# A change to a kernel

A Trainium2 kernel in raw Bass. Each change is traced through the code before it is run; then its result is given, and at the end why.

## The inputs

From the reference program:

~~~python
kernel_name = 'mk_macaron_d1_jaxref_r8_10ed35'
~~~

The reference program's inputs, by name, type and shape:

~~~text
L0_attn_x: float32 [8, 512, 128]
L0_attn_ln_w: float32 [128]
L0_attn_ln_b: float32 [128]
L0_attn_tmk: float32 [128]
L0_attn_tmv: float32 [128]
L0_attn_tmr: float32 [128]
L0_attn_decay_w: float32 [128]
L0_attn_Wk: float32 [128, 128]
L0_attn_Wv: float32 [128, 128]
L0_attn_Wr: float32 [128, 128]
L0_attn_Wo: float32 [128, 128]
L0_ffn_wf: float32 [128, 128]
L0_ffn_uf: float32 [128, 128]
L0_ffn_bf: float32 [128]
L0_ffn_wi: float32 [128, 128]
L0_ffn_ui: float32 [128, 128]
L0_ffn_bi: float32 [128]
L0_ffn_wc: float32 [128, 128]
L0_ffn_uc: float32 [128, 128]
L0_ffn_bc: float32 [128]
L0_ffn_wo: float32 [128, 128]
L0_ffn_uo: float32 [128, 128]
L0_ffn_bo: float32 [128]
L0_ffn_in_c: float32 [128]
~~~

## The kernel

This version passes the check below. Lines that stand in the diff are not repeated here, as marked.

~~~python
from contextlib import ExitStack
import concourse.bass as bass
from concourse import mybir
F32 = mybir.dt.float32
F32R = mybir.dt.float32r
ALU = mybir.AluOpType
ACT = mybir.ActivationFunctionType
P = 128
T = 8
N = 512
NT = N // P
# ... lines 12 to 20 stand in the diff
            return ctx.enter_context(nc.sbuf_tensor(name, shape, dt))
# ... lines 22 to 35 stand in the diff
        minus_half = sb("minus_half", [P, NT])
        bn = sb("bn", [P, 3, 2, NT, 6])
        mv = sb("mv", [P, 3, 2, NT, 2])
        sc = sb("sc", [P, 3, 2, 8, NT])
        y_rows = sb("y_rows", [P, 2, NT, P])
        x_hi, x_lo = sb("x_hi", [P, T, N], F32R), sb("x_lo", [P, T, N], F32R)
# ... lines 42 to 48 stand in the diff
        a = sb("a", [P, N])
        a_hi, a_lo = sb("a_hi", [P, 2, N + 2], F32R), sb("a_lo", [P, 2, N + 2], F32R)
        k_sb, kv, s_sb = sb("k_sb", [P, N]), sb("kv", [P, N]), sb("s_sb", [P, N])
# ... lines 52 to 61 stand in the diff
                S[name] = sem(name)
            return S[name]
        V = {n: v_cols[:, i:i + 1] for i, n in enumerate(VECTORS)}
        gate_bias = [V["bi"], V["bc"], V["bf"]]
        gate_fn = [ACT.Sigmoid, ACT.Tanh, ACT.Sigmoid]
        def wait(eng, name, value):
            if isinstance(value, int) and value <= 0:
                return
            eng.wait_ge(s(name), value)
        def run_slots(eng, slot, first, loop_from, loop_to, last):
            for i in range(first, loop_from):
                slot(i, i % 2)
            if loop_to > loop_from:
                assert (loop_to - loop_from) % 2 == 0 and loop_from % 2 == 0
                if LOOPS:
                    with eng.Fori(loop_from, loop_to - 1, 2) as i:
                        slot(i, 0)
                        slot(i + 1, 1)
                else:
                    for i in range(loop_from, loop_to):
                        slot(i, i % 2)
            for i in range(loop_to, last):
                slot(i, i % 2)
        def flat(tile):
            return tile.rearrange("p n d -> p (n d)")
        block = ctx.enter_context(nc.Block())
        def load_weights(eng, group):
            eng.dma_start(w_t[:, 4 * group:4 * group + 4], weights[:, 4 * group:4 * group + 4]).then_inc(s(f"w{group}_loaded"), 16)
        @block.sync
        def _(sp):
            sp.dma_start(X[:, 0], x[0]).then_inc(s("x0_loaded"), 16)
            load_weights(sp, 0)
            sp.dma_start(X[:, 1], x[1]).then_inc(s("x1_loaded"), 16)
# ... lines 95 to 112 stand in the diff
                                        scale=sc[:, ln, par, scale_at, n:n + 1], bias=sc[:, ln, par, bias_at, n:n + 1])
                i.then_inc(s(done), 1)
            act.wait_ge(s("v_loaded"), 16)
            sc_e.activation(decay[:], V["decay_w"], ACT.Sigmoid).then_inc(s("decay_ready"), 1)
            act.wait_ge(s("w1_loaded"), 16)
            sc_e.activation(flat(wc_hi[:]), flat(w_t[:, 4:8]), ACT.Copy).then_inc(s("wc_hi"), 1)
            def y0(t, par):
                if isinstance(t, int) and t >= T:
                    return
                wait(act, "sc0", t + 1)
                wait(act, "t0", t - 1)
                normalise(y_rows[:, par], X[:, t], 0, par, 1, 3, "y0")
            def hi0(t, par):
                if isinstance(t, int) and t >= T:
                    return
                wait(act, "t0", t + 1)
                sc_e.activation(x_hi[:, t], ps_t[:], ACT.Copy).then_inc(s("x0_hi"), 1)
            y0(0, 0)
            hi0(0, 0)
            y0(1, 1)
            def slot0(t, par):
                for hf in range(2):
                    cols = slice(hf * HALF, (hf + 1) * HALF)
                    for g in range(GATES):
                        wait(act, f"gate1_mm{hf}", GATES * t + g + 1)
# ... lines 138 to 153 stand in the diff
                normalise(z_rows[:, par], x1[:, par], 1, par, 1, 3, "z1")
            def a1(t, par):
# ... lines 156 to 181 stand in the diff
                    wait(act, "kv", t)
                    sc_e.activation(k_sb[:], ps_k[:], ACT.Copy).then_inc(s("k"), 1)
                if before:
                    wait(act, "sc2", tp + 1)
                    wait(act, "t2", tp - 1)
                    normalise(y_rows[:, qpar], X[:, tp], 2, qpar, 1, 3, "y2")
                if now:
# ... lines 189 to 196 stand in the diff
                    sc_e.activation(x_hi[:, qpar], ps_t[:], ACT.Copy).then_inc(s("x2_hi"), 1)
                if nxt:
                    z1(t + 1, qpar)
                    a1(t + 1, qpar)
                if before:
                    for g in range(GATES):
                        wait(act, "gate2_mm", GATES * tp + g + 1)
# ... lines 204 to 223 stand in the diff
            def chain(ops, own, t, done_at):
                for n, op in enumerate(ops):
                    i = op()
                    if n + 1 in done_at:
                        i.then_inc(s(done_at[n + 1]), 1)
                        if n + 1 < len(ops):
                            wait(pool, done_at[n + 1], t + 1)
                    else:
                        i.then_inc(s(own), 1)
                        wait(pool, own, (len(ops) - len(done_at)) * t + n + 1 - sum(d <= n for d in done_at))
            def scalars(ln, t, par, own, done, used):
                mean, var = mv[:, ln, par, :, 0], mv[:, ln, par, :, 1]
                q = [sc[:, ln, par, i] for i in range(8)]
                wait(pool, used, t - 1)
                by, plus = (1.0 + EPS, EPS * EPS) if ln == 1 else (1.0, EPS)
                ops = [
                    lambda: g_e.tensor_scalar(q[0], var, by, plus, ALU.mult, ALU.add),
                    lambda: g_e.tensor_tensor(q[1], q[0], minus_half[:], ALU.pow),
                    lambda: g_e.tensor_scalar(q[2], mean, -1.0, 0.0, ALU.mult, ALU.add),
                    lambda: g_e.tensor_tensor(q[3], q[2], q[1], ALU.mult),
                ]
                if ln == 1:
                    ops += [
                        lambda: g_e.tensor_scalar(q[4], var, 1.0, EPS, ALU.mult, ALU.add),
                        lambda: g_e.tensor_tensor(q[7], q[4], minus_half[:], ALU.pow),
                        lambda: g_e.tensor_tensor(q[6], q[2], q[7], ALU.mult),
                        lambda: g_e.tensor_scalar(q[5], q[7], 1.0, 1.0, ALU.mult, ALU.add),
                    ]
                chain(ops, own, t, {4: done, 8: "sc1b"} if ln == 1 else {4: done})
            def sc0(t, par):
                if isinstance(t, int) and t >= T:
# ... lines 255 to 261 stand in the diff
                    j = t - 1
                    for prev in range(2):
                        i = g_e.tensor_scalar(mix[:, 2 * j + prev], w_t[:, 8 + j], tm_cols[:, 2 * j + prev:2 * j + prev + 1],
                                              0.0, ALU.mult, ALU.add)
                    if j == 2:
                        i.then_inc(s("mix_ready"), 1)
                if t == 5:
                    g_e.tensor_scalar(flat(mix_hi[:]), flat(mix[:]), 1.0, 0.0, ALU.mult, ALU.add).then_inc(s("mix_hi"), 1)
                if t == 6:
                    pool.wait_ge(s("mix_hi"), 1)
                    g_e.tensor_tensor(flat(mix_lo[:]), flat(mix[:]), flat(mix_hi[:]).bitcast(F32), ALU.subtract).then_inc(s("mix_lo"), 1)
            pool.wait_ge(s("w2_loaded"), 16)
            pool.wait_ge(s("tm_ready"), 1)
            def slot0(t, par):
                if t == 5:
                    pool.wait_ge(s("mix_ready"), 1)
                for hf in range(2):
                    cols = slice(hf * HALF, (hf + 1) * HALF)
                    wait(pool, f"gate1_{hf}", GATES * t + 2)
# ... lines 281 to 292 stand in the diff
                for n in range(NT):
# ... lines 294 to 312 stand in the diff
                    scalars(2, tp, qpar, "own2", "sc2", "y2")
                if nxt:
# ... lines 315 to 331 stand in the diff
            def stats(src, ln, t, par, own, done, used):
                wait(dve, used, t - 1)
                for n in range(NT):
                    i = v_e.bn_stats(bn[:, ln, par, n], src[:, n])
                i.then_inc(s(own), 1)
                wait(dve, own, t + 1)
# ... lines 338 to 343 stand in the diff
                stats(X[:, t], 0, t, par, "bn0", "mv0", "sc0")
            def lo0(t, par):
                if isinstance(t, int) and t >= T:
                    return
                wait(dve, "x0_hi", t + 1)
                v_e.tensor_tensor(x_lo[:, t], ps_t[:], x_hi[:, t].bitcast(F32),
                                  ALU.subtract).then_inc(s("x0_lo"), 1)
            v_e.memset(a_hi[:, :, 0:2].bitcast(F32), 0.0)
            v_e.memset(a_lo[:, :, 0:2].bitcast(F32), 0.0).then_inc(s("pad_ready"), 1)
            dve.wait_ge(s("x0_loaded"), 16)
            stats0(0, 0)
            dve.wait_ge(s("v_loaded"), 16)
            v_e.tensor_copy(c[:], V["in_c"].to_broadcast([P, N])).then_inc(s("c_init"), 1)
            dve.wait_ge(s("c_init"), 1)
            v_e.tensor_copy(c_hi[:], c[:]).then_inc(s("c_init"), 1)
            dve.wait_ge(s("c_init"), 2)
            v_e.tensor_tensor(c_lo[:], c[:], c_hi[:].bitcast(F32), ALU.subtract).then_inc(s("c_init"), 1)
            dve.wait_ge(s("w0_loaded"), 16)
            v_e.tensor_copy(flat(wx_hi[:]), flat(w_t[:, 0:4])).then_inc(s("wx_hi"), 1)
            dve.wait_ge(s("wx_hi"), 1)
            v_e.tensor_tensor(flat(wx_lo[:]), flat(w_t[:, 0:4]), flat(wx_hi[:]).bitcast(F32), ALU.subtract).then_inc(s("wx_ready"), 1)
            dve.wait_ge(s("wc_hi"), 1)
            v_e.tensor_tensor(flat(wc_lo[:]), flat(w_t[:, 4:8]), flat(wc_hi[:]).bitcast(F32), ALU.subtract).then_inc(s("wc_ready"), 1)
            for j, name in enumerate(("tmk", "tmv", "tmr")):
                v_e.tensor_copy(tm_cols[:, 2 * j:2 * j + 1], V[name])
                i = v_e.tensor_scalar(tm_cols[:, 2 * j + 1:2 * j + 2], V[name], -1.0, 1.0, ALU.mult, ALU.add)
            i.then_inc(s("tm_ready"), 1)
            lo0(0, 0)
            dve.wait_ge(s("x1_loaded"), 16)
# ... lines 373 to 401 stand in the diff
                wait(dve, "a", t + 1)
                wait(dve, "r_mm", t - 1)
# ... lines 404 to 419 stand in the diff
                    v_e.tensor_tensor(kv[:], ps_v[:], k_sb[:], ALU.mult).then_inc(s("kv"), 1)
                    wait(dve, "kv", t + 1)
# ... lines 422 to 427 stand in the diff
                    v_e.tensor_tensor(ro[:], ps_o[:], r_sb[:], ALU.mult).then_inc(s("ro"), 1)
                if before:
                    wait(dve, "x2_hi", tp + 1)
                    v_e.tensor_tensor(x_lo[:, qpar], ps_t[:], x_hi[:, qpar].bitcast(F32), ALU.subtract).then_inc(s("x2_lo"), 1)
                if now:
                    wait(dve, "t3", t + 1)
                    wait(dve, "res1", t + 1)
                    v_e.tensor_tensor(flat(X[:, t]), ps_o[:], flat(res[:, par]), ALU.add).then_inc(s("x2"), 1)
                if nxt:
                    split_a(t + 1, qpar)
                if now:
                    wait(dve, "x2", t + 1)
                    stats(X[:, t], 2, t, par, "bn2", "mv2", "sc2")
                if before:
                    wait(dve, "gate2", GATES * (tp + 1))
                    v_e.tensor_tensor(fc[:], gate[:, 2], c[:], ALU.mult).then_inc(s("fc2"), 1)
                    wait(dve, "fc2", tp + 1)
                    wait(dve, "ig2", tp + 1)
                    v_e.tensor_tensor(c[:], fc[:], ig[:], ALU.add).then_inc(s("c2"), 1)
                    wait(dve, "c2", tp + 1)
# ... lines 448 to 474 stand in the diff
            def product3(dst, w_hi, w_lo, r_hi, r_lo, start, stop):
                t_e.matmul(dst, w_hi, r_hi, start=start, stop=False)
                t_e.matmul(dst, w_lo, r_hi, start=False, stop=False)
                return t_e.matmul(dst, w_hi, r_lo, start=False, stop=stop)
            def transpose4(dst, src):
                for n in range(NT):
                    i = t_e.transpose(dst[:, n * P:(n + 1) * P], src[:, n], ident[:])
                return i
            pe.wait_ge(s("ident_ready"), 1)
            def t0(t, par):
                if isinstance(t, int) and t >= T:
                    return
# ... lines 487 to 510 stand in the diff
                    for g in range(GATES):
                        wait(pe, f"gate1_{hf}", GATES * (t - 1) + g + 1 if not isinstance(t, int) or t else 0)
                        dst = ps_half[hf][g][:, :HALF]
                        product3(dst, wx_hi[:, g], wx_lo[:, g], x_hi[:, t, cols], x_lo[:, t, cols], True, False)
# ... lines 515 to 536 stand in the diff
                product3(dst, mix_hi[:, 2 * j], mix_lo[:, 2 * j], a_hi[:, par, row], a_lo[:, par, row], True, False)
                product3(dst, mix_hi[:, 2 * j + 1], mix_lo[:, 2 * j + 1], a_hi[:, par, prev], a_lo[:, par, prev],
                         False, True).then_inc(s(done), 1)
# ... lines 540 to 554 stand in the diff
                    mixed(ps_k[:], 0, par, "k_mm")
                    wait(pe, "kv", t)
                    mixed(ps_v[:], 1, par, "v_mm")
                    wait(pe, "xo2", t - 1)
                    mixed(ps_r[:], 2, par, "r_mm")
                    wait(pe, "scan", t + 1)
                    wait(pe, "x2", t)
# ... lines 562 to 567 stand in the diff
                    for g in range(GATES):
                        wait(pe, "gate2", GATES * (tp - 1) + g + 1 if not isinstance(t, int) or tp else 0)
                        product3(ps_gate[g][:], wc_hi[:, g], wc_lo[:, g], c_hi[:], c_lo[:], True, False)
                if now:
                    wait(pe, "ro", t + 1)
                    transpose4(ps_o, ro.rearrange("p (n d) -> p n d", n=NT)).then_inc(s("t3"), 1)
                if nxt:
                    t1(t + 1, qpar)
                if before:
                    wait(pe, "x2_lo", tp + 1)
# ... lines 578 to 593 stand in the diff
    import numpy as np
    import concourse.bacc as bacc
    from concourse.bass_utils import run_bass_kernel_spmd
    nc = bacc.Bacc("TRN2", target_bir_lowering=False, num_devices=1)
    arrays = {}
    def dram(name, array):
        arrays[name] = np.ascontiguousarray(array)
        return nc.dram_tensor(name, arrays[name].shape, mybir.dt.from_np(arrays[name].dtype), kind="ExternalInput").ap()
    x = dram("x", inputs["L0_attn_x"].reshape(T, NT, P, P).transpose(0, 2, 1, 3))
# ... lines 603 to 608 stand in the diff
~~~

## The check

Each version is built for the chip and then run in the instruction-level simulator with its race detector on. The run must end, and the outputs must be finite and agree with the reference within bounds. A version can fail by a data race, a semaphore race, a deadlock, NaN or inf, wrong values, a read of memory that it has not written, or a refusal by the build. The simulator fills memory that was never written with NaN and refuses most reads of bytes that still belong to an earlier tile.

## Change 1, to the kernel above

~~~diff
--- before.py
+++ after.py
@@ -12,9 +12,9 @@
 HALF = N // 2
 EPS = 1e-5
 WEIGHTS = ["wi", "wc", "wf", "wo", "ui", "uc", "uf", "uo", "Wk", "Wv", "Wr", "Wo"]
-VECTORS = ["bi", "bc", "bf", "in_c", "decay_w", "ln_w", "ln_b", "tmk", "tmv", "tmr"]
+VECTORS = ["bi", "bc", "bf", "bo", "in_c", "decay_w", "ln_w", "ln_b", "tmk", "tmv", "tmr"]
 GATES = 3
-def macaron_kernel(nc, x, out, weights, vectors, bo):
+def macaron_kernel(nc, x, out, weights, vectors):
     ctx = ExitStack()
     with ctx:
         def sb(name, shape, dt=F32):
@@ -22,14 +22,13 @@
         def sem(name):
             return ctx.enter_context(nc.semaphore(name))
         X = sb("X", [P, T, NT, P])
-        XO = sb("XO", [P, T, NT, P])
+        H = sb("H", [P, T, N])
         w_t = sb("w_t", [P, len(WEIGHTS), P])
         wx_hi, wx_lo = sb("wx_hi", [P, 4, P], F32R), sb("wx_lo", [P, 4, P], F32R)
         wc_hi, wc_lo = sb("wc_hi", [P, 4, P], F32R), sb("wc_lo", [P, 4, P], F32R)
         mix = sb("mix", [P, 6, P])
         mix_hi, mix_lo = sb("mix_hi", [P, 6, P], F32R), sb("mix_lo", [P, 6, P], F32R)
         v_cols = sb("v_cols", [P, len(VECTORS)])
-        bo_row, ones_row = sb("bo_row", [1, P]), sb("ones_row", [1, P])
         tm_cols = sb("tm_cols", [P, 6])
         decay = sb("decay", [P, 1])
         ident = sb("ident", [P, P])
@@ -42,7 +41,7 @@
         gate = sb("gate", [P, GATES, N])
         ig, fc, c = sb("ig", [P, N]), sb("fc", [P, N]), sb("c", [P, N])
         c_hi, c_lo = sb("c_hi", [P, N], F32R), sb("c_lo", [P, N], F32R)
-        cuo = sb("cuo", [P, NT, P])
+        cuo = sb("cuo", [P, N])
         x1 = sb("x1", [P, 2, NT, P])
         z_rows = sb("z_rows", [P, 2, NT, P])
         res = sb("res", [P, 2, NT, P])
@@ -52,10 +51,13 @@
         r_sb, ro = sb("r_sb", [P, N]), sb("ro", [P, N])
         bank = [ctx.enter_context(nc.psum_tensor(f"bank{i}", [P, N], F32)) for i in range(8)]
         ps_t = bank[0]
-        ps_xo = bank[1:3]
+        ps_h = bank[1:5]
         ps_half = [bank[2:5], bank[5:8]]
         ps_k, ps_v, ps_r, ps_o = bank[1], bank[2], bank[3], bank[4]
         ps_gate = bank[5:8]
+        ps_last = bank[3], bank[4]
+        ps_out = bank[0], bank[1]
+        LAST = list(range(T - 2, T)) + list(range(T - 2))
         S = {}
         def s(name):
             if name not in S:
@@ -95,18 +97,15 @@
             for t in range(2, T):
                 sp.dma_start(X[:, t], x[t]).then_inc(s("x_loaded"), 16)
             load_weights(sp, 2)
-            def store(t, _):
-                wait(sp, "out_ready", t + 1)
+            for n, t in enumerate(LAST):
+                sp.wait_ge(s("out_ready"), n + 1)
                 sp.dma_start(out[t], X[:, t]).then_inc(s("stored"), 16)
-            for t in range(T):
-                store(t, 0)
             sp.wait_ge(s("stored"), 16 * T)
         @block.scalar
         def _(act):
             sc_e = nc.scalar
             act.dma_start(v_cols[:], vectors).then_inc(s("v_loaded"), 16)
             load_weights(act, 1)
-            act.dma_start(bo_row[:], bo.rearrange("(a n) -> a n", a=1)).then_inc(s("bo_loaded"), 16)
             def normalise(dst, src, ln, par, scale_at, bias_at, done):
                 for n in range(NT):
                     i = sc_e.activation(dst[:, n], src[:, n], ACT.Identity,
@@ -138,16 +137,18 @@
                         wait(act, f"ig1_{hf}" if g < 2 else f"fc1_{hf}", t)
                         sc_e.activation(gate[:, g, cols], ps_half[hf][g][:, :HALF], gate_fn[g],
                                         bias=gate_bias[g]).then_inc(s(f"gate1_{hf}"), 1)
-                    if hf == 0:
-                        hi0(t + 1, 1 - par)
-                y0(t + 2, par)
-            run_slots(act, slot0, 0, 2, T - 2, T)
-            def xo1(t):
-                wait(act, "xo1_mm", t + 1)
-                sc_e.activation(flat(XO[:, t]), ps_xo[t % 2][:], ACT.Copy).then_inc(s("xo1"), 1)
+                    if hf == 0 and isinstance(t, int) and t == 0:
+                        hi0(1, 1)
+                        y0(2, 0)
+                    elif hf == 0:
+                        hi0(t + 2, par)
+                if isinstance(t, int) and t == 0:
+                    hi0(2, 0)
+                y0(t + 3, 1 - par)
+            run_slots(act, slot0, 0, 2, T - 4, T)
             def tanh1(t):
-                wait(act, "hpre1", t)
-                sc_e.activation(flat(XO[:, t]), flat(XO[:, t]), ACT.Tanh).then_inc(s("h1"), 1)
+                wait(act, "h1_mm", t + 1)
+                sc_e.activation(H[:, t], ps_h[t % 4][:], ACT.Tanh, bias=V["bo"]).then_inc(s("h1"), 1)
             def z1(t, par):
                 wait(act, "sc1", t + 1)
                 wait(act, "t1", t - 1)
@@ -156,26 +157,17 @@
                 wait(act, "t1", t + 1)
                 wait(act, "a_lo", t)
                 sc_e.activation(a[:], ps_t[:], ACT.Identity, scale=V["ln_w"], bias=V["ln_b"]).then_inc(s("a"), 1)
-            xo1(0)
-            wait(act, "cuo1_mm", 1)
-            sc_e.activation(flat(cuo[:]), bank[3][:], ACT.Copy).then_inc(s("cuo1"), 1)
-            xo1(1)
-            act.wait_ge(s("hpre1_first"), 1)
-            tanh1(0)
-            xo1(2)
-            xo1(3)
-            tanh1(1)
-            xo1(4)
-            xo1(5)
+            for t in range(5):
+                tanh1(t)
             z1(0, 0)
-            xo1(6)
+            tanh1(5)
             a1(0, 0)
-            xo1(7)
+            tanh1(6)
+            tanh1(7)
             def slot1(t, par):
                 tp, qpar = t - 1, 1 - par
                 now = not (isinstance(t, int) and t >= T)
                 nxt = not (isinstance(t, int) and t + 1 >= T)
-                nxt2 = not (isinstance(t, int) and t + 2 >= T)
                 before = not (isinstance(t, int) and t < 1)
                 if now:
                     wait(act, "k_mm", t + 1)
@@ -189,8 +181,6 @@
                     wait(act, "r_mm", t + 1)
                     wait(act, "ro", t)
                     sc_e.activation(r_sb[:], ps_r[:], ACT.Sigmoid).then_inc(s("r"), 1)
-                if nxt2:
-                    tanh1(t + 2)
                 if before:
                     wait(act, "t2", tp + 1)
                     wait(act, "xo2_mm", tp - 1)
@@ -204,20 +194,23 @@
                         wait(act, "ig2" if g < 2 else "fc2", tp)
                         sc_e.activation(gate[:, g], ps_gate[g][:], gate_fn[g],
                                         bias=gate_bias[g]).then_inc(s("gate2"), 1)
-                    wait(act, "xo2_mm", tp + 1)
-                    sc_e.activation(flat(XO[:, tp]), ps_r[:], ACT.Copy).then_inc(s("xo2"), 1)
+                    if not (isinstance(t, int) and tp >= T - 2):
+                        wait(act, "xo2_mm", tp + 1)
+                        sc_e.activation(H[:, tp], ps_r[:], ACT.Copy).then_inc(s("xo2"), 1)
             run_slots(act, slot1, 0, 2, 6, T + 1)
             wait(act, "cuo2_mm", 1)
-            sc_e.activation(flat(cuo[:]), bank[1][:], ACT.Copy).then_inc(s("cuo2"), 1)
-            for t in range(T):
+            sc_e.activation(cuo[:], bank[5][:], ACT.Copy).then_inc(s("cuo2"), 1)
+            for t in range(T - 2, T):
+                wait(act, "h2_mm", t - T + 3)
+                sc_e.activation(H[:, t], ps_last[t - T + 2][:], ACT.Tanh, bias=V["bo"]).then_inc(s("h2"), 1)
+            for t in range(T - 2):
                 wait(act, f"hpre2_{t % 2}", t // 2 + 1)
-                sc_e.activation(flat(XO[:, t]), flat(XO[:, t]), ACT.Tanh).then_inc(s("h2"), 1)
+                sc_e.activation(H[:, t], H[:, t], ACT.Tanh, bias=V["bo"]).then_inc(s("h2"), 1)
         @block.gpsimd
         def _(pool):
             g_e = nc.gpsimd
             g_e.memset(ident[:], 0.0).then_inc(s("pool_init"), 1)
             g_e.memset(minus_half[:], -0.5).then_inc(s("pool_init"), 1)
-            g_e.memset(ones_row[:], 1.0).then_inc(s("ones_ready"), 1)
             pool.wait_ge(s("pool_init"), 2)
             g_e.affine_select(out=ident[:], in_=ident[:], compare_op=ALU.not_equal, fill=1.0,
                               base=0, pattern=[[-1, P]], channel_multiplier=1).then_inc(s("ident_ready"), 1)
@@ -255,7 +248,7 @@
                     return
                 wait(pool, "mv0", t + 1)
                 scalars(0, t, par, "own0", "sc0", "y0")
-            for t in range(2):
+            for t in range(3):
                 sc0(t, t % 2)
             def mix_part(t):
                 if t in (1, 2, 3):
@@ -281,12 +274,9 @@
                     wait(pool, f"c1_{hf}", t)
                     g_e.tensor_tensor(ig[:, cols], gate[:, 0, cols], gate[:, 1, cols],
                                       ALU.mult).then_inc(s(f"ig1_{hf}"), 1)
-                    if hf == 0:
-                        sc0(t + 2, par)
-                        mix_part(t)
-            run_slots(pool, slot0, 0, 2, T - 2, T)
-            def hpre(t, done):
-                g_e.tensor_tensor(flat(XO[:, t]), flat(XO[:, t]), flat(cuo[:]), ALU.add).then_inc(s(done), 1)
+                sc0(t + 3, 1 - par)
+                mix_part(t)
+            run_slots(pool, slot0, 0, 2, 2, T)
             def res1(t, par):
                 wait(pool, "sc1b", t + 1)
                 wait(pool, "x2", t - 1)
@@ -294,19 +284,12 @@
                     i = g_e.tensor_scalar(res[:, par, n], x1[:, par, n], sc[:, 1, par, 5, n:n + 1],
                                           sc[:, 1, par, 6, n:n + 1], ALU.mult, ALU.add)
                 i.then_inc(s("res1"), 1)
-            wait(pool, "cuo1", 1)
-            wait(pool, "xo1", 2)
-            hpre(1, "hpre1")
             wait(pool, "mv1", 1)
             scalars(1, 0, 0, "own1", "sc1", "z1")
             res1(0, 0)
-            wait(pool, "xo1", 3)
-            hpre(2, "hpre1")
             def slot1(t, par):
                 tp, qpar = t - 1, 1 - par
                 nxt = not (isinstance(t, int) and t + 1 >= T)
-                nxt2 = not (isinstance(t, int) and t + 2 >= T)
-                nxt3 = not (isinstance(t, int) and t + 3 >= T)
                 before = not (isinstance(t, int) and t < 1)
                 if before:
                     wait(pool, "mv2", tp + 1)
@@ -315,17 +298,14 @@
                     wait(pool, "mv1", t + 2)
                     scalars(1, t + 1, qpar, "own1", "sc1", "z1")
                     res1(t + 1, qpar)
-                if nxt3:
-                    wait(pool, "xo1", t + 4)
-                    hpre(t + 3, "hpre1")
                 if before:
                     wait(pool, "gate2", GATES * tp + 2)
                     wait(pool, "c2", tp)
                     g_e.tensor_tensor(ig[:], gate[:, 0], gate[:, 1], ALU.mult).then_inc(s("ig2"), 1)
-            run_slots(pool, slot1, 0, 2, 4, T + 1)
+            run_slots(pool, slot1, 0, 2, 6, T + 1)
             wait(pool, "cuo2", 1)
-            for t in range(0, T, 2):
-                hpre(t, "hpre2_0")
+            for t in (1, 3, 5):
+                g_e.tensor_tensor(H[:, t], H[:, t], cuo[:], ALU.add).then_inc(s("hpre2_1"), 1)
         @block.vector
         def _(dve):
             v_e = nc.vector
@@ -338,6 +318,14 @@
                 for n in range(NT):
                     i = v_e.bn_aggr(mv[:, ln, par, n], bn[:, ln, par, n])
                 i.then_inc(s(done), 1)
+            def bn_part(src, ln, par, n, own):
+                i = v_e.bn_stats(bn[:, ln, par, n], src[:, n])
+                if n == NT - 1:
+                    i.then_inc(s(own), 1)
+            def aggregate_part(ln, par, n, done):
+                i = v_e.bn_aggr(mv[:, ln, par, n], bn[:, ln, par, n])
+                if n == NT - 1:
+                    i.then_inc(s(done), 1)
             def stats0(t, par):
                 if isinstance(t, int) and t >= T:
                     return
@@ -373,29 +361,48 @@
             stats0(1, 1)
             dve.wait_ge(s("x_loaded"), 16 * (T - 2))
             stats0(2, 0)
+            dve.wait_ge(s("sc0"), 2)
+            stats0(3, 1)
             def slot0(t, par):
+                ahead = not (isinstance(t, int) and t + 4 >= T)
                 for hf in range(2):
                     cols = slice(hf * HALF, (hf + 1) * HALF)
+                    def between(n):
+                        if ahead and hf == 0:
+                            bn_part(X[:, t + 4], 0, par, n, "bn0")
+                        elif ahead and n < 2:
+                            aggregate_part(0, par, 2 * n, "mv0")
+                            aggregate_part(0, par, 2 * n + 1, "mv0")
+                    if ahead:
+                        if hf == 0:
+                            wait(dve, "sc0", t + 3)
+                        else:
+                            wait(dve, "bn0", t + 5)
                     wait(dve, f"gate1_{hf}", GATES * (t + 1))
                     v_e.tensor_tensor(fc[:, cols], gate[:, 2, cols], c[:, cols], ALU.mult).then_inc(s(f"fc1_{hf}"), 1)
+                    between(0)
                     wait(dve, f"fc1_{hf}", t + 1)
                     wait(dve, f"ig1_{hf}", t + 1)
                     v_e.tensor_tensor(c[:, cols], fc[:, cols], ig[:, cols], ALU.add).then_inc(s(f"c1_{hf}"), 1)
+                    between(1)
                     wait(dve, f"c1_{hf}", t + 1)
                     v_e.tensor_copy(c_hi[:, cols], c[:, cols]).then_inc(s(f"c1_hi{hf}"), 1)
+                    between(2)
                     wait(dve, f"c1_hi{hf}", t + 1)
                     v_e.tensor_tensor(c_lo[:, cols], c[:, cols], c_hi[:, cols].bitcast(F32),
                                       ALU.subtract).then_inc(s(f"c1_lo{hf}"), 1)
-                    if hf == 0:
-                        lo0(t + 1, 1 - par)
-                stats0(t + 3, 1 - par)
+                    between(3)
+                    if hf == 0 and isinstance(t, int) and t == 0:
+                        lo0(1, 1)
+                lo0(t + 2, par)
             run_slots(dve, slot0, 0, 2, T - 4, T)
             def front1(t, par):
-                wait(dve, "h1", t + 1)
+                wait(dve, "th", t + 1)
                 wait(dve, "res1", t - 1)
                 wait(dve, "z1", t - 1)
-                v_e.scalar_tensor_tensor(out=flat(x1[:, par]), in0=flat(XO[:, t]), scalar=0.5, in1=flat(X[:, t]),
+                v_e.scalar_tensor_tensor(out=flat(x1[:, par]), in0=ps_t[:], scalar=0.5, in1=flat(X[:, t]),
                                          op0=ALU.mult, op1=ALU.add).then_inc(s("x1"), 1)
+            def stats1(t, par):
                 wait(dve, "x1", t + 1)
                 stats(x1[:, par], 1, t, par, "bn1", "mv1", "sc1b")
             def split_a(t, par):
@@ -404,16 +411,16 @@
                 v_e.tensor_copy(a_hi[:, par, 2:], a[:]).then_inc(s("a_hi"), 1)
                 wait(dve, "a_hi", t + 1)
                 v_e.tensor_tensor(a_lo[:, par, 2:], a[:], a_hi[:, par, 2:].bitcast(F32), ALU.subtract).then_inc(s("a_lo"), 1)
-            dve.wait_ge(s("cuo1"), 1)
-            dve.wait_ge(s("xo1"), 1)
-            v_e.tensor_tensor(flat(XO[:, 0]), flat(XO[:, 0]), flat(cuo[:]), ALU.add).then_inc(s("hpre1_first"), 1)
             front1(0, 0)
+            stats1(0, 0)
             def slot1(t, par):
                 tp, qpar = t - 1, 1 - par
                 now = not (isinstance(t, int) and t >= T)
                 nxt = not (isinstance(t, int) and t + 1 >= T)
                 nxt2 = not (isinstance(t, int) and t + 2 >= T)
                 before = not (isinstance(t, int) and t < 1)
+                if nxt2:
+                    front1(t + 2, par)
                 if now:
                     wait(dve, "k", t + 1)
                     wait(dve, "v_mm", t + 1)
@@ -422,6 +429,9 @@
                     wait(dve, "o_mm", t)
                     v_e.tensor_tensor_scan(s_sb[:], decay[:, 0:1].to_broadcast([P, N]), kv[:], 0.0,
                                            ALU.mult, ALU.add).then_inc(s("scan"), 1)
+                if nxt2:
+                    stats1(t + 2, par)
+                if now:
                     wait(dve, "o_mm", t + 1)
                     wait(dve, "r", t + 1)
                     wait(dve, "t3", t)
@@ -448,27 +458,27 @@
                     v_e.tensor_copy(c_hi[:], c[:]).then_inc(s("c2_hi"), 1)
                     wait(dve, "c2_hi", tp + 1)
                     v_e.tensor_tensor(c_lo[:], c[:], c_hi[:].bitcast(F32), ALU.subtract).then_inc(s("c2_lo"), 1)
-                if nxt2:
-                    front1(t + 2, par)
-            dve.wait_ge(s("cuo1_mm"), 1)
+            front1(1, 1)
+            stats1(1, 1)
+            dve.wait_ge(s("h1_mm"), T)
             v_e.tensor_copy(c[:], V["in_c"].to_broadcast([P, N])).then_inc(s("c_init"), 1)
             dve.wait_ge(s("c_init"), 4)
             v_e.tensor_copy(c_hi[:], c[:]).then_inc(s("c_init"), 1)
             dve.wait_ge(s("c_init"), 5)
             v_e.tensor_tensor(c_lo[:], c[:], c_hi[:].bitcast(F32), ALU.subtract).then_inc(s("c_init"), 1)
-            front1(1, 1)
             split_a(0, 0)
             run_slots(dve, slot1, 0, 2, 6, T + 1)
             dve.wait_ge(s("cuo2"), 1)
             def hpre2(t):
-                v_e.tensor_tensor(flat(XO[:, t]), flat(XO[:, t]), flat(cuo[:]), ALU.add).then_inc(s("hpre2_1"), 1)
-            hpre2(1)
-            for t in range(T):
-                if t % 2 == 0 and t + 3 < T:
-                    hpre2(t + 3)
-                wait(dve, "h2", t + 1)
-                v_e.scalar_tensor_tensor(out=flat(X[:, t]), in0=flat(XO[:, t]), scalar=0.5, in1=flat(X[:, t]),
+                v_e.tensor_tensor(H[:, t], H[:, t], cuo[:], ALU.add).then_inc(s("hpre2_0"), 1)
+            hpre2(0)
+            hpre2(2)
+            for n, t in enumerate(LAST):
+                wait(dve, "th2", n + 1)
+                v_e.scalar_tensor_tensor(out=flat(X[:, t]), in0=ps_out[n % 2][:], scalar=0.5, in1=flat(X[:, t]),
                                          op0=ALU.mult, op1=ALU.add).then_inc(s("out_ready"), 1)
+                if n == 1:
+                    hpre2(4)
         @block.tensor
         def _(pe):
             t_e = nc.tensor
@@ -487,24 +497,13 @@
                 wait(pe, "y0", t + 1)
                 wait(pe, "x0_lo", t)
                 transpose4(ps_t, y_rows[:, par]).then_inc(s("t0"), 1)
-            def project_rows(dst, t, done):
-                for n in range(NT):
-                    rows = slice(n * P, (n + 1) * P)
-                    i = product3(dst[:, rows], x_hi[:, t, rows], x_lo[:, t, rows], wx_hi[:, 3], wx_lo[:, 3], True, True)
-                i.then_inc(s(done), 1)
-            def final_c(dst, done):
-                for n in range(NT):
-                    rows = slice(n * P, (n + 1) * P)
-                    product3(dst[:, rows], c_hi[:, rows], c_lo[:, rows], wc_hi[:, 3], wc_lo[:, 3], True, False)
-                    i = t_e.matmul(dst[:, rows], ones_row[:], bo_row[:], start=False, stop=True)
-                i.then_inc(s(done), 1)
             t0(0, 0)
             pe.wait_ge(s("wx_ready"), 1)
             pe.wait_ge(s("wc_ready"), 1)
             pe.wait_ge(s("c_init"), 3)
-            pe.wait_ge(s("ones_ready"), 1)
             def slot0(t, par):
                 wait(pe, "x0_lo", t + 1)
+                first = isinstance(t, int) and t == 0
                 for hf in range(2):
                     cols = slice(hf * HALF, (hf + 1) * HALF)
                     wait(pe, f"c1_lo{hf}", t)
@@ -515,22 +514,38 @@
                         product3(dst, wc_hi[:, g], wc_lo[:, g], c_hi[:, cols], c_lo[:, cols], False, True)\
                             .then_inc(s(f"gate1_mm{hf}"), 1)
                     if hf == 0:
-                        t0(t + 1, 1 - par)
+                        t0(1, 1) if first else t0(t + 2, par)
+                if first:
+                    t0(2, 0)
             run_slots(pe, slot0, 0, 2, T - 2, T)
-            def xo1(t):
-                wait(pe, "xo1", t - 1)
-                project_rows(ps_xo[t % 2], t, "xo1_mm")
+            def out1(t):
+                wait(pe, "h1", t - 3)
+                product3(ps_h[t % 4][:], wx_hi[:, 3], wx_lo[:, 3], x_hi[:, t], x_lo[:, t], True, False)
+                if t == 0:
+                    pe.wait_ge(s("c1_lo0"), T)
+                    pe.wait_ge(s("c1_lo1"), T)
+                product3(ps_h[t % 4][:], wc_hi[:, 3], wc_lo[:, 3], c_hi[:], c_lo[:], False, True).then_inc(s("h1_mm"), 1)
+            def th(t):
+                wait(pe, "h1", t + 1)
+                if isinstance(t, int) and t < 2:
+                    wait(pe, "x1", t)
+                else:
+                    wait(pe, "a", t - 1)
+                transpose4(ps_t, H[:, t].rearrange("p (n d) -> p n d", n=NT)).then_inc(s("th"), 1)
+            pe.wait_ge(s("gate1_0"), GATES * T)
+            out1(0)
             pe.wait_ge(s("gate1_1"), GATES * T)
-            xo1(0)
-            pe.wait_ge(s("c1_lo0"), T)
-            pe.wait_ge(s("c1_lo1"), T)
-            pe.wait_ge(s("bo_loaded"), 16)
-            final_c(bank[3], "cuo1_mm")
-            for t in range(1, 6):
-                xo1(t)
+            th(0)
+            out1(1)
+            th(1)
+            for t in range(2, 7):
+                out1(t)
             def t1(t, par):
                 wait(pe, "z1", t + 1)
-                wait(pe, "x2_lo", t - 1)
+                if isinstance(t, int) and t < 2:
+                    wait(pe, "x1", t + 2)
+                else:
+                    wait(pe, "x2_lo", t - 1)
                 transpose4(ps_t, z_rows[:, par]).then_inc(s("t1"), 1)
             def mixed(dst, j, par, done):
                 row, prev = slice(2, N + 2), slice(1, N + 1)
@@ -540,15 +555,17 @@
             t1(0, 0)
             pe.wait_ge(s("pad_ready"), 1)
             pe.wait_ge(s("mix_lo"), 1)
-            xo1(6)
-            xo1(7)
-            pe.wait_ge(s("xo1"), T)
+            out1(7)
+            pe.wait_ge(s("h1"), T)
             pe.wait_ge(s("c_init"), 6)
             def slot1(t, par):
                 tp, qpar = t - 1, 1 - par
                 now = not (isinstance(t, int) and t >= T)
                 nxt = not (isinstance(t, int) and t + 1 >= T)
+                nxt2 = not (isinstance(t, int) and t + 2 >= T)
                 before = not (isinstance(t, int) and t < 1)
+                if nxt2:
+                    th(t + 2)
                 if now:
                     wait(pe, "a_lo", t + 1)
                     wait(pe, "k", t)
@@ -562,6 +579,7 @@
                     t_e.matmul(ps_o[:], w_t[:, 11], s_sb[:], start=True, stop=True).then_inc(s("o_mm"), 1)
                 if before:
                     wait(pe, "y2", tp + 1)
+                    wait(pe, "x1", t + 3 if not isinstance(t, int) else min(t + 3, T))
                     wait(pe, "a", t + 1 if not isinstance(t, int) else min(t + 1, T))
                     transpose4(ps_t, y_rows[:, qpar]).then_inc(s("t2"), 1)
                     wait(pe, "c2_lo", tp)
@@ -578,16 +596,28 @@
                     for g in range(GATES):
                         product3(ps_gate[g][:], wx_hi[:, g], wx_lo[:, g], x_hi[:, qpar], x_lo[:, qpar], False, True)\
                             .then_inc(s("gate2_mm"), 1)
+                    last = isinstance(t, int) and tp >= T - 2
+                    if last and tp == T - 1:
+                        wait(pe, "x2", T)
                     wait(pe, "r", t + 1 if not isinstance(t, int) else min(t + 1, T))
-                    project_rows(ps_r, qpar, "xo2_mm")
+                    if last and tp == T - 2:
+                        wait(pe, "xo2", T - 2)
+                    product3(ps_last[tp - T + 2][:] if last else ps_r[:], wx_hi[:, 3], wx_lo[:, 3],
+                             x_hi[:, qpar], x_lo[:, qpar], True, False if last else True).then_inc(s("xo2_mm"), 1)
             run_slots(pe, slot1, 0, 2, 6, T + 1)
             pe.wait_ge(s("c2_lo"), T)
-            final_c(bank[1], "cuo2_mm")
+            product3(bank[5][:], wc_hi[:, 3], wc_lo[:, 3], c_hi[:], c_lo[:], True, True).then_inc(s("cuo2_mm"), 1)
+            for last in ps_last:
+                product3(last[:], wc_hi[:, 3], wc_lo[:, 3], c_hi[:], c_lo[:], False, True).then_inc(s("h2_mm"), 1)
+            for n, t in enumerate(LAST):
+                wait(pe, "h2", n + 1)
+                wait(pe, "out_ready", n - 1)
+                transpose4(ps_out[n % 2], H[:, t].rearrange("p (n d) -> p n d", n=NT)).then_inc(s("th2"), 1)
 LOOPS = False
 _WEIGHTS = {"wi": "L0_ffn_wi", "wc": "L0_ffn_wc", "wf": "L0_ffn_wf", "wo": "L0_ffn_wo",
             "ui": "L0_ffn_ui", "uc": "L0_ffn_uc", "uf": "L0_ffn_uf", "uo": "L0_ffn_uo",
             "Wk": "L0_attn_Wk", "Wv": "L0_attn_Wv", "Wr": "L0_attn_Wr", "Wo": "L0_attn_Wo"}
-_VECTORS = {"bi": "L0_ffn_bi", "bc": "L0_ffn_bc", "bf": "L0_ffn_bf", "in_c": "L0_ffn_in_c",
+_VECTORS = {"bi": "L0_ffn_bi", "bc": "L0_ffn_bc", "bf": "L0_ffn_bf", "bo": "L0_ffn_bo", "in_c": "L0_ffn_in_c",
             "decay_w": "L0_attn_decay_w", "ln_w": "L0_attn_ln_w", "ln_b": "L0_attn_ln_b",
             "tmk": "L0_attn_tmk", "tmv": "L0_attn_tmv", "tmr": "L0_attn_tmr"}
 def kernel(**inputs):
@@ -603,6 +633,6 @@
     weights = dram("weights", np.stack([inputs[_WEIGHTS[k]] for k in WEIGHTS]).transpose(2, 0, 1))
     vectors = dram("vectors", np.stack([inputs[_VECTORS[k]] for k in VECTORS], axis=1))
     out = nc.dram_tensor("out", (T, P, NT, P), F32, kind="ExternalOutput").ap()
-    macaron_kernel(nc, x, out, weights, vectors, dram("bo", inputs["L0_ffn_bo"]))
+    macaron_kernel(nc, x, out, weights, vectors)
     r = run_bass_kernel_spmd(nc, [arrays], core_ids=[0])
     return np.ascontiguousarray(r.results[0]["out"].transpose(0, 2, 1, 3)).reshape(T, N, P)
~~~

### Trace

1. Hunks in order.
 - `VECTORS` gains "bo"; the `bo` argument, `bo_row`, `ones_row` and their semaphores go.
 - `XO` becomes `H [P, T, N]`; `cuo` becomes `[P, N]`.
 - PSUM names: `ps_h = bank[1:5]`, `ps_last = bank 3, 4`, `ps_out = bank 0, 1`, `LAST = [6,7,0..5]`.
 - sync: stores follow `LAST`.
 - scalar: `hi0`/`y0` run one step further ahead; `tanh1` reads `ps_h`; the tail has `h2` for 6, 7, then 0..5.
 - gpsimd: `sc0` one step further ahead; `hpre` only in the tail for 1, 3, 5.
 - vector: `stats0` interleaved through `between`; `lo0` ahead; `front1` reads `ps_t`; new tail.
 - tensor: `out1`, `th`, new `t1`/`t2` waits, `ps_last`, transposes of `H` into `ps_out`.

2. First loop, bank 0 (`ps_t`). PE order: t0(0); slot 0: hf0, t0(1), hf1, t0(2); slot 1: hf0, t0(3). `t0` waits `y0` >= t+1 and `x0_lo` >= t, so the previous image was consumed by DVE, and `x0_lo` itself follows `x0_hi` (`lo0` waits `x0_hi`, t+1). Both readers are done before the overwrite. ACT's read and DVE's read of bank 0 are ordered by the same wait.

3. Does the run-ahead deadlock? PE slot 0 needs `x0_lo` 1, then hf0 of gates. t0(1) needs y0 2 (ACT issued y0(1) before slot0). ACT slot 0: hf0 gates, hi0(1) (needs t0 2), y0(2,0): `sc0` 3, `t0` 1. Pool preamble runs sc0(0..2); sc0(2) needs `mv0` 3, `y0` >= 1. DVE: stats0(2) waits `sc0` >= 1, then `sc0` >= 2, stats0(3): no circle, since sc0(1) needs only mv0 2. ACT hf1 gates, hi0(2): t0(2) on PE after hf1, needs x0_lo 2, which DVE gives by `lo0(1, 1)` after hf0. Then y0(3,1): sc0 4, `t0` 2. Pool sc0(3) runs after its slot 0. DVE slot 0 end: lo0(2). Middle t=3: PE hf0, t0(5) needs y0 6 (ACT slot 2 end: y0(5)) and x0_lo 5 (DVE slot 2 end: lo0(4)). Consistent. Last: t=6, t0(8) returns. PE loops to T-2 = 6 with T=8; `t + 2` at symbolic t up to 5 is 7. ACT loops 2..4: y0(t+3) at most 6. DVE likewise, t+4 <= 7.

4. `between` counts. `own` bn0 rises once per t; slot t makes bn0 reach t+5 at n=3 of hf0; hf1 waits bn0 t+5 and aggregates 0,1 then 2,3, raising `mv0` at n=3 to t+5. Prior total is 4 from stats0(0..3). The bn buffer for par: overwritten by t+4 after bn_aggr of t+2, both DVE. The mv overwrite: `sc0` >= t+3 means scalars for t+2 done, which read mv[par]. Is the bn WAR covered too? sc0 t+3 follows mv0 t+3, the aggregate of t+2. Deadlock: DVE slot 0 waits sc0 3 (preamble). Slot 1 waits sc0 4: Pool's slot 0 end, which needs mv0 4, given before the loop, and `scalars` waits y0 >= t-1 = 2. Good. But is the `t` symbolic test `ahead` right when t is register? LOOPS is False, so ints.

5. `sc` WAR in scalars: sc0(t+3) waits `used` y0 >= t+2, counting normalise t+1, the same parity slot. y0 is incremented once by the last of four activations. ACT's y0(t+1) is given before its slot end t-1... Pool at slot t end: fine.

6. `x_hi` in the second phase: x_hi[:, qpar] for tp=0 is written by ACT in slot1(1), while `out1(0..7)` read x_hi[:, t]. ACT waits `t2`, which PE issues later than all out1 reads; PE completes in order by the Trainium skill's TensorEngine page. Closed.

7. Second stage, banks. `ps_half = bank[2:5], bank[5:8]`. out1(0) writes bank 1: unused by the first loop, and `gate1_0` >= 24 frees 2–4. out1(1) bank 2, out1(2) bank 3, out1(3) bank 4, out1(4) bank 1 with h1 >= 1. out1(0)'s accumulate needs c1_lo0, c1_lo1 = 8, so DVE's last half is done. `gate1_1` is waited after. Then th(0): h1 >= 1 and "x1" 0 skipped; bank 0's last readers are hi0(7) and lo0(7); x0_lo 8 was waited by slot0(7) on PE. Closed.
 th(1): h1 >= 2, but out1(1) is issued before it: PE order out1(0), th(0), out1(1), th(1). x1 >= 1 frees bank 0. out1(6) waits h1 >= 3; ACT tanh1(0..4) are queued. t1(0): z1 >= 1, x1 >= 2.

8. Circle around x1? DVE after slot0: front1(0) (th 1), stats1(0), front1(1) (th 2; res1 >= 0 skipped; z1 >= 0 skipped), stats1(1) waits "sc1b" >= 0, skipped. Then `h1_mm` >= 8: PE's out1(7) follows t1(0), which needs z1 1. ACT: tanh 0..4, z1(0) needs sc1 1, Pool needs mv1 1 from stats1(0). tanh1(5) needs h1_mm 6, PE's out1(5), before t1. Then a1(0): t1 1. tanh1(6), tanh1(7): out1(7) waits h1 >= 4, done. PE `h1` >= 8. No circle. DVE then writes c: safe after h1_mm 8, as c_hi readers are done. `c` itself is also read only by DVE. c_init 6.

9. slot1(0) PE: th(2): h1 3; `a` >= 1: bank 0 was last read by a1(0) on ACT. Next a_lo 1. DVE: split_a(0) waits `a` and writes a_lo, then slot1(0): front1(2,0): th 3, res1 >= 1, z1 >= 1; x1[:, 0] is read by Pool res1(0) and ACT z1(0). Closed. Next t1(1) at slot 0 end (nxt): t=1: z1 >= 2, x1 >= 3: th(2)'s reader done. ACT z1(1) in slot 0: sc1 2, Pool slot1(0): mv1 2, fine. a1(1): t1 2.
 slot1(1): th(3): wait a >= 2. Then t2 (tp=0): y2 1, x1 >= 4, a 2. DVE slot1(1) starts with front1(3,1) requiring res1 >= 2, z1 >= 2; Pool res1(1) in slot1(0) waits "x2" >= 0. Fine. t1(2): x2_lo >= 1 (t2(0)'s consumer); x2_hi precedes it. Does ACT order match? ACT slot1(1): k, r, y2(0), hi after t2, z1(2), a1(2). z1(2) needs sc1 3: Pool slot1(1): mv2 1 → sc2(0), then mv1 3 from stats1(2) in DVE slot1(0). res1(2) there waits x2 >= 1. Fine.
 
10. Middle DVE sequence in slot t: front1(t+2) first; needs z1 >= t+1 (z1(t) was in ACT slot t-1), res1 >= t+1 from Pool slot t-1. th(t+2) needs `a` >= t+1: ACT a1(t), slot t-1. Closed. stats1(t+2) waits sc1b >= t+1; and bn1 raised. Does `stats1`'s sc1b protect mv[1, par]? sc1b is the eighth op of chain, so the var read by q[4] is done. The removed h1 wait in the residual is replaced by th.

11. X: front1(t+2) reads X[:, t+2]; x2 write to X[:, t] is DVE. Earlier stats0 reads DVE; y0 normalise ACT reads X[:, t] long before, and x2 follows through k chain. In phase 2, `H[:, tp]` is written by ACT `xo2` for tp<6, after `h1` write on ACT and PE's th(tp) read: ACT waits xo2_mm tp+1, later on PE than th. Closed.

12. Last trips, PE. t=7 (tp=6): x1 wait min(10,8)=8; a 8; t2; `wait(pe,"r",8)`; last: xo2 >= 6; writes ps_last[0] = bank 3 with start=True, stop=False. bank 3 is ps_r: r 8 means ACT's sigmoid of slot 7 read it, and xo2 6 means xo2(5) copied. Bank 3 then stays open. t=8 (tp=7): now is false, so no ps_r write; x2 >= 8 frees bank 4 (ps_o), whose reader is DVE x2 of slot 7; writes bank 4. `ro` read of ps_o precedes. ACT waits `xo2_mm` tp-1 at before: t=8: >= 6, fine. PE mixed `ps_r` wait xo2 >= t-1 at t=7: 6, and xo2(5) is by ACT slot 6. Fine.
 ACT in slot 7 skips xo2; any waiter beyond 6? PE t=7 only 6. Closed. x_hi[:, qpar] at tp=7 overwrites parity 1 (tp=5): ACT wait xo2_mm >= 6. For tp=6: >= 5. Closed. x_lo write by DVE: waits x2_hi, closes it.

13. Tail PE: c2_lo 8; bank 5 = ps_gate[0]: read by ACT gate2 of tp=7, and c2_lo 8 follows gate2 24. cuo2_mm. Then banks 3, 4 accumulate, h2_mm 1, 2. ACT: cuo from bank 5, then h2 for t=6,7 waiting h2_mm 1, 2. Bias bo there; for t<6 bias added after cuo sum. `hpre2_{t%2}`: hpre2_0 by DVE for 0, 2, 4; hpre2_1 by Pool for 1, 3, 5. ACT t=4 waits hpre2_0 3: DVE issues hpre2(4) after n=1 of LAST, waiting th2 2, from h2 2. Closed. H reads by Pool/DVE: xo2 writes ordered by cuo2, a later ACT increment. Is ACT completion in order? ACT is strict FIFO; the race detector sees the increment on the same engine, the same form the earlier `wait` on cuo used for later counts.

14. Tail banks: ps_out[0] = bank 0, [1] = bank 1. Bank 0's last reader: hi/lo of tp=7, x2_lo 8 waited on PE. Bank 1 = ps_k: last read by ACT k(7); PE waits a later ACT increment, and `r` 8. out_ready n-1 frees the bank of n-2. H reads wait `h2` n+1, order 6,7,0.. matches. Stores: out_ready n+1 in LAST order. DVE X write in place, X[:, 7] x2 stats earlier on DVE, and y2 read by ACT done. sync's `stored` counts only at 128.

15. Is the `c_init` or `th` semaphore raced, or are waits on `h1` mixed? Each has one incrementing engine; `gate1_{hf}` likewise; `stored` counts only at 128. `hpre2_0` and `_1` have one engine each. `mix_part` moved to Pool slot end: t=5 waits `mix_ready` at slot start; mix j=2 at t=3. mix_hi at 5, mix_lo at 6. Closed.
 Memory: H replaces XO at equal size; `bn_part` and `scalar_tensor_tensor` with one PSUM input are legal; the transpose takes fp32 into PSUM as before.
 Numerics: wx_hi[:, 3] stationary with x moving gives wo x, [d, token], so bo is per partition; c matches. The transposition to rows follows. Correct.

16. Same-engine reads: DVE `front1(0)` to `stats1` waits x1; `hpre2` on H untouched by DVE before. The final X read is of x2 8, waited by stats. ACT tail `H[:, t]` in place waits hpre2. The DVE `c` copy after the last c_lo: c_lo write of slot0(7) against c_init writes, PE's h1_mm 8 followed c1_lo 8.

17. Forecast: every new access closes on a wait. The riskiest is bank 0 shared by th, t1 and t2, closed by `wait(pe, "x1", t + 3 ...)` with the `a` and `x2_lo` waits. A pass is expected; the left-out lines leave some doubt.

Verdict before the run: it passes the check (chance of passing: 80 in 100).

### Result

The version passed the check.

## Why change 1 passed

A near version deadlocked:

~~~text
DeadlockException: Deadlock detected!
simulate(): machine quiescent with 50 timeline(s) still parked — deadlock:
  core 0 I-1298: parked on SemWait { wait: SyncWait { sync_type: semaphore, id: 181, ant_name: Some("th"), wait_mode: sem_ge_imm, wait_value: Some(3), wait_reg: None }, receive_overhead_ns: 11 }
  core 0 I-2200: parked on SemWait { wait: SyncWait { sync_type: semaphore, id: 128, ant_name: Some("a"), wait_mode: sem_ge_imm, wait_value: Some(2), wait_reg: None }, receive_overhead_ns: 29 }
~~~

From that version to this one:

~~~diff
--- before.py
+++ after.py
@@ -531,5 +531,5 @@
                     wait(pe, "x1", t)
                 else:
-                    wait(pe, "a", t)
+                    wait(pe, "a", t - 1)
                 transpose4(ps_t, H[:, t].rearrange("p (n d) -> p n d", n=NT)).then_inc(s("th"), 1)
             pe.wait_ge(s("gate1_0"), GATES * T)
~~~

The riskiest place is bank 0 (`ps_t`), shared in slot 1 by `th`, `t1` and `t2`. In slot t PE issues `th(t + 2)` first. The previous bank 0 image is `t1(t)`, read by `a1(t)`, whose increment brings `a` to t + 1. `wait(pe, "a", t - 1)`, called with t + 2, asks for exactly t + 1. For `th(2)` that is `a` >= 1, from `a1(0)`, which ACT issues before slot 1.

The near version had `wait(pe, "a", t)`, so `th(2)` asked for `a` >= 2. That count comes from `a1(1)`, which waits `t1` >= 2; PE issues `t1(1)` at the end of that same slot, behind `th(2)`. PE therefore waits on its own later instruction.

The message fits. I-1298 waits `th` >= 3, which is DVE's `front1(2)`. I-2200 waits `a` >= 2; only PE and DVE wait on `a`, and DVE is held at `th`, so it is PE's `th(2)`.

The deciding rule comes from the code: a wait at the head of a slot may ask only for increments that need nothing later on the same queue. A lower value would leave the read by `a1` unordered with the overwrite; that was not run.

On a chip. No chip run of this version is shown, and a pass in the simulator leaves that open.

The trace in hindsight. The forecast was right. Steps 9 and 10 decided it. Step 9 takes `th(2)` with `a` >= 1 from `a1(0)` and `th(3)` with `a` >= 2. Step 10 gives the general form, `th(t + 2)` needing `a` >= t + 1 from `a1(t)`. For t = 0 that is the `a1(0, 0)` issued before the loop. Step 17 named bank 0 as the riskiest place, which is where the near version broke.

One detail of step 9 is false: in `slot1(1)` ACT issues `y2(0)` before `r`, not after it, since the `if before:` block with `normalise(y_rows[:, qpar], X[:, tp], 2, qpar, 1, 3, "y2")` stands ahead of the sigmoid. The forecast does not rest on that order. 

The pass settles, for the simulator, the doubt in step 13 about ACT increments ordering earlier ACT work, and the run-ahead questions of steps 3 and 8. Step 17's reserve about left-out lines proved to hide no fault.

To carry over. When a transpose into a shared PSUM bank moves to the head of a software-pipelined slot, check that its wait covers exactly the bank's last reader, and that this count needs nothing issued later on the same engine's queue.
